# Embedding, local and full attention, then top-two mixture of experts

A Trainium2 kernel in raw Bass, and a series of changes to it. Each change is traced through the code, then its result is given.

The kernel runs eight attention stages, local and full for each of four batches, listed in `STAGES`; each stage is a loop of sixteen units, each unit two half slots. TensorE computes score rows, transposed scores, projections and expert products; VectorE takes row maxima and adds results into `h`; ScalarE does exponentials and copies out of PSUM; GpSimd masks, gathers and scatters; the sync queue moves data. Projections, transposes and expert products share the two PSUM banks `R`, handed out in job order by `claim`, while `SC`, `ST` and `OB` serve scores and attention output. Batches 0 and 1 route their rows through sorted expert tiles, and batches 2 and 3 run every expert densely. Every crossing between engines, and each reuse of a ring slot, is ordered by a counting semaphore whose target is a constant or is computed from stage, unit or job number.

## The inputs

The reference program's inputs, by name, type and shape:

~~~text
x: int32 [4, 512]
L0_tok_W: float32 [50257, 256]
L0_attn_Wq: float32 [256, 256]
L0_attn_bq: float32 [256]
L0_attn_Wk: float32 [256, 256]
L0_attn_bk: float32 [256]
L0_attn_Wv: float32 [256, 256]
L0_attn_bv: float32 [256]
L0_attn_Wo: float32 [256, 256]
L0_attn_bo: float32 [256]
L0_ffn_W_qkv: float32 [256, 768]
L0_ffn_b_qkv: float32 [768]
L0_ffn_W_gate: float32 [256, 8]
L0_ffn_b_gate: float32 [8]
L0_ffn_W_experts: float32 [8, 256, 256]
L0_ffn_b_experts: float32 [8, 256]
~~~

## The kernel

This version passes the check below. Parts that the changes do not touch are left out, as marked.

~~~python
from contextlib import ExitStack
import numpy as np
import concourse.bass as bass
from concourse import mybir
F32 = mybir.dt.float32
BF16 = mybir.dt.bfloat16
I32 = mybir.dt.int32
U32 = mybir.dt.uint32
ALU = mybir.AluOpType
ACT = mybir.ActivationFunctionType
AX = mybir.AxisListType
P = 128
B = 4
T = 512
NT = T // P
D = 256
NC = D // P
H = 16
HD = D // H
G = 4
GH = H // G
E = 8
TOP_K = 2
PARTS = 3
PRODUCTS = (((0, 1), (0, 2)), ((1, 0), (1, 1)), ((0, 0), (2, 0)))
THIRDS = len(PRODUCTS)
NB = 2 * THIRDS
SHIFT_ROW = NB * HD
KROWS = SHIFT_ROW + 2
VW = 32
VSTRIDE = 20
VCOLS = (H - 1) * VSTRIDE + VW
UNITS = G * NT
EPS = 1e-5
NEG = -1.0e38
SCALE = float(HD) ** -0.5
TWO_ONES = float(np.array([0x3F803F80], np.uint32).view(np.float32)[0])
LOCAL, FULL = 0, 1
LEAD = (7, 6)
TILES = (2, 4)
MAXIMA = (3, 4)
BANKS = (2, 4)
PV_LAG = (3, 2)
ALONE_FROM = 10
WARM, WARM_X = 6, 17
START_STACK, START_SHIFT = 15, 24
START_HEADS = {20: (0,), 21: (1,), 22: (2,), 23: (3,), 24: (4,), 25: (5, 6)}
STAGES = ((LOCAL, 0), (LOCAL, 1), (LOCAL, 2), (FULL, 0), (LOCAL, 3), (FULL, 1), (FULL, 2), (FULL, 3))
LAST = len(STAGES) - 1
STAGE = {kb: s for s, kb in enumerate(STAGES)}
START = -1
TOGETHER = tuple(kind == LOCAL or b == B - 1 for kind, b in STAGES)
PREPS = {
    START: (("local", 1, 11), ("local", 0, 0)),
    0: (("local", 1, -15), ("local", 2, 1)),
    1: (("out", 0, 0), ("full", 0, 9)),
    2: (("full", 0, -23), ("out", 1, 0), ("local", 3, 9)),
    3: (("out", 2, 0), ("full", 1, 1)),
# ... lines 59 to 63 left out
START_SLOTS, VS_ONES = 26, 5
HALF_SLOTS = 2 * UNITS
X_STEP = (6, 7)
Q_STEPS = {"first": (9, 10, 11, 12), "second": (10, 11, 14, 16), "later": (9, 11, 13, 15)}
V_STEPS = {"first": (13, 14), "second": (19, 21), LOCAL: (10, 12), FULL: (8, 8, 9, 10)}
GATE_STEP, COMB_STEP, EB_STEP = 10, 22, (25, 27)
SPLIT_STEP = 20
BIAS_PRODUCTS = ((0, 0), (0, 1), (0, 2), (1, 0), (1, 1), (2, 0))
BIAS_ROWS = E + 1
STACK_ROWS = len(BIAS_PRODUCTS) * E + PARTS
BO_SLOT = 5
AO_STEP, WO_STEP = (2, 6), (8, 9)
GATE_STEPS, DENSE_GATE_STEPS = 13, 9
READ_LATER = ("q", "ex", "dx", "o", "eb", "route")
SPARSE = 2
PAIR_TILES = SPARSE * NT
EXPERT_TILES = 2 * PAIR_TILES + E
TILE_JOBS = EXPERT_TILES // 2
BLOCKS = 2 * NT * 2
ROUTE_STEPS = 13
SCATTER_STEP = 4
DENSE_JOBS = 2 * E
W_RING, X_RING, Y_RING = 5, 3, 2
KEEP_STEP = 3
LOAD_STEP, W_STEP, DENSE_W_STEP, STORE_STEP, ADD_STEP = -5, -3, -4, 4, 6
EX_BEFORE = {2: 0, 0: DENSE_JOBS, 3: DENSE_JOBS + TILE_JOBS}
W_BEFORE = {2: 0, 0: E, 3: E + EXPERT_TILES}
def at(b, per_batch, k):
    return b * per_batch + k
def summed_before(per_stage):
    return [sum(per_stage[STAGES[i][0]] for i in range(s)) for s in range(len(STAGES) + 1)]
ROWS_BEFORE = summed_before([H * n for n in TILES])
MAXIMA_BEFORE = summed_before([H * n for n in MAXIMA])
SCORES_BEFORE = summed_before([UNITS * n for n in BANKS])
V_BEFORE = summed_before([len(V_STEPS[kind]) for kind in (LOCAL, FULL)])
MASKS_BEFORE = summed_before([UNITS, 0])
# ... lines 100 to 103 left out
def maxima_up_to(s, k):
    return MAXIMA_BEFORE[s] + (k + 1 if STAGES[s][0] == FULL else k + 1 + k // 2 + 1)
def maxima_up_to_row(r):
    s = next(i for i in range(len(STAGES)) if ROWS_BEFORE[i] <= r < ROWS_BEFORE[i + 1])
    return maxima_up_to(s, r - ROWS_BEFORE[s])
def rows_beside(s, u):
    kind = STAGES[s][0]
    head = u + LEAD[kind]
    if head < H:
        return [(s, TILES[kind] * head + i) for i in range(TILES[kind])]
    if s == LAST:
        return []
    after = STAGES[s + 1][0]
    first, end = (-(-TILES[after] * LEAD[after] * (head - H + j) // LEAD[kind]) for j in (0, 1))
    return [(s + 1, k) for k in range(first, end)]
def gate_step_no(b, k):
    return GATE_STEPS * min(b, SPARSE) + DENSE_GATE_STEPS * max(b - SPARSE, 0) + k
# ... lines 121 to 126 left out
def begun(s, t):
    per = BANKS[STAGES[s][0]]
    return SCORES_BEFORE[s] + per * (t // 2) + per // 2 * (t % 2) + 1
def first_rows(t):
    return [(0, TILES[LOCAL] * head + i) for head in START_HEADS.get(t, ()) for i in range(TILES[LOCAL])]
def units_times_v(s, u):
    if u == 0:
        return [(s - 1, j) for j in range(UNITS - 1 - TOGETHER[s - 1], UNITS)] if s > 0 else []
    if not TOGETHER[s] or s == LAST and u > ALONE_FROM:
        return [(s, u - 1)]
    first = u - PV_LAG[STAGES[s][0]]
    return [(s, first), (s, first + 1)] if first >= 0 and first % 2 == 0 else []
def shift_turned(s, u):
    if u % 4 == 2 and (u < 12 or s < LAST):
        return G * s + u // 4 + 1
    return None
def shift_half(s, u):
    return 1 if u == 14 and FULL in (STAGES[s][0], STAGES[min(s + 1, LAST)][0]) else STAGES[s][0]
def output_turned(s, u):
# ... lines 146 to 150 left out
    return None
def q_step(p):
    return Q_STEPS[("first", "second")[p] if p < 2 else "later"]
def v_step(p):
    return V_STEPS[("first", "second")[p] if p < 2 else STAGES[p][0]]
def prep_jobs(what, b, step):
# ... lines 157 to 196 left out
JOBS = all_jobs()
JOB = {job: n for n, job in enumerate(JOBS)}
def tower(nc, x, tok_w, wq, bq, wk, bk, wv, bv, wo, bo, wqkv, bqkv, wg, bg, wexp, bexp, out):
    with ExitStack() as ctx:
        def sb(name, shape, dt=F32):
            return ctx.enter_context(nc.sbuf_tensor(name, shape, dt))
        def sem(name):
            return ctx.enter_context(nc.semaphore(name))
# ... lines 205 to 210 left out
        AOT = xT_local
# ... lines 212 to 230 left out
        QS = [sb(f"QS{k}", [P, H, T], BF16) for k in (0, 1)]
        KS = [sb(f"KS{k}", [P, H, T], BF16) for k in (0, 1)]
        VS = [sb(f"VS{k}", [P, NT, VCOLS]) for k in range(3)]
        prob = sb("prob", [P, 2, GH, T])
        prob_local = prob[:, :, :, :].rearrange("p s i (a w) -> p s a i w", a=2)
        OT = sb("OT", [P, T])
        AO = sb("AO", [P, NT, D])
        AF = AO
# ... lines 239 to 297 left out
        SC = [ctx.enter_context(nc.psum_tensor(f"SC{i}", [P, T], F32)) for i in (0, 1)]
        ST = [ctx.enter_context(nc.psum_tensor(f"ST{i}", [P, T], F32)) for i in range(3)]
        OB = ctx.enter_context(nc.psum_tensor("OB", [P, T], F32))
        R = [ctx.enter_context(nc.psum_tensor(f"R{i}", [P, T], F32)) for i in (0, 1)]
        x_sorted = nc.dram_tensor("x_sorted", [EXPERT_TILES * P, D], F32).ap()
        y_sorted = nc.dram_tensor("y_sorted", [EXPERT_TILES * P, D], F32).ap()
        scratch = [nc.dram_tensor(f"scratch{s}", [4, HD, PARTS, 8, T], BF16).ap() for s in range(len(STAGES))]
# ... lines 305 to 384 left out
        QK_LOADS, OTHER_LOADS = 8, 12
        STACK_PIECES = 2 * THIRDS
        STACK_LOADS = 16 * STACK_PIECES
        STACK_SLOT = 2
        block = ctx.enter_context(nc.Block())
        def bank_of(job):
            return R[JOB[job] % 2]
        def xT_of(p):
            kind, b = STAGES[p]
            return xT_local if kind == LOCAL else xT_full[b % 2]
        def xn_of(p):
            kind, b = STAGES[p]
            return xn_local if kind == LOCAL or b >= SPARSE else xn_full[b]
        def dense_no(b, e):
            return at(b - SPARSE, E, e)
        def shift_row(s, g, j):
            row = QS[s % 2][SHIFT_ROW + j:SHIFT_ROW + j + 1, g * GH:(g + 1) * GH, :]
            return row.rearrange("o i (t c) -> o (i t) c", c=P)
        def ring_count(n, ring):
            return 16 * (n // ring + 1)
# ... lines 405 to 418 left out
        def _(sp):
# ... lines 420 to 486 left out
            def zero_sorted(j):
                sp.dma_start(x_sorted[j * P:(j + 1) * P, :], ys[0][:, 0, :]).then_inc(s_filled, 16)
# ... lines 489 to 497 left out
            def store_outputs(i):
                sp.wait_ge(s_ys, i + 1)
                sp.dma_start(y_sorted[2 * i * P:2 * (i + 1) * P, :].rearrange("(j p) d -> p j d", p=P),
                             ys[i % Y_RING][:, :, :]).then_inc(s_stored[i % Y_RING], 16)
            def load_weights(b, e):
                n = W_BEFORE[b] + e
                if n == 0:
                    sp.wait_ge(s_qk_ps, at(STAGE[LOCAL, B - 1], 4, 4))
                    sp.wait_ge(s_v_ps, V_BEFORE[STAGE[LOCAL, B - 1] + 1])
                if n >= W_RING:
                    sp.wait_ge(s_ex_ps, last_bank(n - W_RING) + 1)
                sp.dma_start(w_exp[n % W_RING][:, :, :], wexp[e].rearrange("(c p) n -> p c n", p=P))\
                    .then_inc(s_w_dense[dense_no(b, e) % W_RING], 16)
# ... lines 511 to 544 left out
            for m in range(2):
                sp.wait_ge(s_written[m], 32 * PARTS * len(STAGES))
            for k in range(Y_RING):
                sp.wait_ge(s_stored[k], ring_count(TILE_JOBS - Y_RING + k, Y_RING))
            sp.wait_ge(s_out, 16 * (B + 1))
        @block.gpsimd
        def _(pool):
            pool.memset(minus_half[:, :], -0.5).then_inc(s_zero, 1)
            pool.memset(eps[:, :], EPS).then_inc(s_zero, 1)
            pool.memset(ident[:, :], 0.0).then_inc(s_zero, 1)
            pool.memset(ident_bf[:, :], 0.0).then_inc(s_zero, 1)
            pool.memset(mask_q[:, :], 0.0).then_inc(s_zero, 1)
            pool.memset(before[:, :, :], 1.0).then_inc(s_zero, 1)
            def gather(b, first=0, end=NT):
                for t in range(b * NT + first, b * NT + end):
                    pool.indirect_dma_start(
                        h[:, t, :], None, tok_w,
                        bass.IndirectOffsetOnAxis(ap=ids[:, t:t + 1].bitcast(U32), axis=0),
                    ).then_inc(s_rows[b], 16)
            pool.wait_ge(s_ids, 16)
            gather(0)
            pool.wait_ge(s_zero, 6)
            for m in (ident, ident_bf):
                pool.affine_select(out=m[:, :], in_=m[:, :], compare_op=ALU.not_equal, fill=1.0, base=0,
# ... lines 569 to 573 left out
            gather(1, 0, NT // 2)
            def expert_constants():
                pool.iota(tile_int[:, :], [[1, EXPERT_TILES]], base=0, channel_multiplier=0).then_inc(s_iota, 1)
                pool.iota(row_int[:, :], [[0, 1]], base=0, channel_multiplier=1).then_inc(s_iota, 1)
                pool.memset(ys[0][:, 0, :], 0.0).then_inc(s_iota, 1)
                pool.memset(ones_bf[:, :], 1.0).then_inc(s_no, 1)
                pool.memset(comb_ones, 1.0).then_inc(s_zero, 1)
                pool.wait_ge(s_iota, 3)
                pool.tensor_copy(tile_no[:, :], tile_int[:, :]).then_inc(s_no, 1)
                pool.tensor_copy(row_no[:, :], row_int[:, :]).then_inc(s_no, 1)
                pool.wait_ge(s_no, 3)
                pool.tensor_scalar(tile_slot[:, :], tile_no[:, :], float(P), None, ALU.mult).then_inc(s_no, 1)
                pool.affine_select(out=tri[:, :], in_=ones_bf[:, :], compare_op=ALU.is_gt, fill=0.0, base=0,
                                   pattern=[[1, P]], channel_multiplier=-1).then_inc(s_no, 1)
            def sort_rows(n):
                b, t, k = n // (NT * TOP_K), n // TOP_K % NT, n % TOP_K
                if n == 0:
                    pool.wait_ge(s_filled, 16 * EXPERT_TILES)
                    pool.wait_ge(s_route, 8)
                pool.indirect_dma_start(
                    x_sorted, bass.IndirectOffsetOnAxis(ap=slots[:, b * NT + t, k:k + 1].bitcast(U32), axis=0),
                    xn_of(STAGE[FULL, b])[:, t, :], None).then_inc(s_sorted[b], 16)
            def gather_weights(j):
                n = W_BEFORE[0] + j
                if j == 0:
                    pool.wait_ge(s_route, 13)
                pool.wait_ge(s_ex_ps, last_bank(n - W_RING) + 1)
                pool.indirect_dma_start(
                    w_exp[n % W_RING][:, :, :].rearrange("p c n -> p (c n)"), None,
# ... lines 603 to 605 left out
            def gather_output(n, k):
                if n == 0 and k == 0:
# ... lines 608 to 611 left out
                    for j in range(Y_RING):
                        pool.wait_ge(s_stored[j], ring_count(TILE_JOBS - Y_RING + j, Y_RING))
                if n >= len(y) and k == 0:
                    pool.wait_ge(s_moe, 2 * (n - len(y) + 1))
                pool.indirect_dma_start(
                    y[n % len(y)][:, k, :], None, y_sorted,
                    bass.IndirectOffsetOnAxis(ap=slots[:, n, k:k + 1].bitcast(U32), axis=0),
                ).then_inc(s_y[n % len(y)], 16)
            def inv_std(p):
                pool.wait_ge(s_mv, at(p, 2, 2))
                pool.tensor_tensor(var_eps[:, :], var[:, :], eps[:, :], ALU.add).then_inc(s_eps, 1)
                pool.wait_ge(s_eps, p + 1)
                pool.tensor_tensor(rstd[:, :], var_eps[:, :], minus_half[:, :], ALU.pow).then_inc(s_rstd, 1)
                if p >= 2:
                    pool.wait_ge(s_rstd, p + 1)
                    pool.tensor_tensor(offset[:, :], neg_mean[:, :], rstd[:, :], ALU.mult).then_inc(s_offset, 1)
            def third_part(p, i):
                pool.wait_ge(s_part2, at(p, 4, i + 1))
                pool.tensor_tensor(parts[:, i, 2, :], rest[:, i % 2, :], parts[:, i, 1, :],
                                   ALU.subtract).then_inc(s_part3, 1)
            def add_bo(n):
                if n == 0:
                    pool.wait_ge(s_bo, 1)
                if n % NT == 0:
                    pool.wait_ge(s_xn, at(STAGE[LOCAL, n // NT], NT, NT))
                pool.tensor_tensor(h[:, n, :], h[:, n, :], o_bias[:, :], ALU.add).then_inc(s_hb, 1)
            def mask(s, u):
                pool.wait_ge(s_prob, SCORES_BEFORE[s] + BANKS[LOCAL] * (u + 1))
                own = prob_local[:, u % 2, u // 2 % 2, :, 0:P]
                pool.affine_select(out=own, in_=own, compare_op=ALU.is_ge, fill=0.0, base=0,
                                   pattern=[[0, GH], [1, P]], channel_multiplier=-1).then_inc(s_masked, 1)
            def split_biases():
                pool.wait_ge(s_w2, 16 * OTHER_LOADS)
                pool.tensor_copy(bias_parts[:, 0, :], exp_bias).then_inc(s_bias_parts, 1)
                pool.wait_ge(s_bias_parts, 1)
                pool.tensor_tensor(bias_rest, exp_bias, bias_parts[:, 0, :], ALU.subtract)\
                    .then_inc(s_bias_parts, 1)
                pool.wait_ge(s_bias_parts, 2)
                pool.tensor_copy(bias_parts[:, 1, :], bias_rest).then_inc(s_bias_parts, 1)
                pool.wait_ge(s_bias_parts, 3)
                pool.tensor_tensor(bias_parts[:, 2, :], bias_rest, bias_parts[:, 1, :], ALU.subtract)\
                    .then_inc(s_bias_parts, 1)
            def split_comb(b):
                n = at(b, 4, 0)
                pool.wait_ge(s_comb, b + 1)
                if b > 0:
                    pool.wait_ge(s_comb_ps, b)
                rows = comb[b % 2][:, :, :]
                pool.tensor_copy(comb_parts[:, :, 0:3, :], rows.unsqueeze(2).to_broadcast([P, NT, 3, E]))\
                    .then_inc(s_comb_parts, 1)
                pool.wait_ge(s_comb_parts, n + 1)
                pool.tensor_tensor(comb_rest[:, :, :], rows, comb_parts[:, :, 0, :], ALU.subtract)\
                    .then_inc(s_comb_parts, 1)
                pool.wait_ge(s_comb_parts, n + 2)
                pool.tensor_copy(comb_parts[:, :, 3:5, :], comb_rest[:, :, :].unsqueeze(2).to_broadcast([P, NT, 2, E]))\
                    .then_inc(s_comb_parts, 1)
                pool.wait_ge(s_comb_parts, n + 3)
                pool.tensor_tensor(comb_parts[:, :, 5, :], comb_rest[:, :, :], comb_parts[:, :, 3, :], ALU.subtract)\
                    .then_inc(s_comb_parts, 1)
            def add_attention(b, g):
                pool.wait_ge(s_norm, G * STAGE[FULL, b] + g + 1)
                pool.wait_ge(s_yb, at(b, 2, 2))
                if b >= SPARSE:
                    pool.wait_ge(s_dense, at(b - SPARSE, NT * E, NT * E))
                columns = slice(g * GH * HD, (g + 1) * GH * HD)
                rows = h[:, b * NT:(b + 1) * NT, columns]
                pool.tensor_tensor(rows, rows, AF[:, :, columns], ALU.add).then_inc(s_yadd, 1)
            def prep(what, b, step):
                if what in ("local", "full"):
                    p = STAGE[(LOCAL, FULL)[what == "full"], b]
                    if step == (3 if p == 1 else 1):
                        inv_std(p)
                    for i in range(4):
                        if step == q_step(p)[i] + 3:
                            third_part(p, i)
                    if what == "local" and p > 1 and step == q_step(p)[3] + 4:
                        for t in range(NT):
                            add_bo(b * NT + t)
                    if what == "full" and step == SPLIT_STEP:
                        split_comb(b)
                if what == "route":
                    for n in range(PAIR_TILES * TOP_K):
                        if step == SCATTER_STEP + n:
                            sort_rows(n)
# ... lines 696 to 714 left out
            for s in range(len(STAGES)):
                kind, b = STAGES[s]
                for u in range(UNITS):
                    if kind == LOCAL:
                        mask(s, u)
                    if (s, u) == (0, 4):
                        gather(3)
                    if s == 0 and BO_SLOT <= u < BO_SLOT + 2 * NT:
                        add_bo(u - BO_SLOT)
                    if (s, u) == (0, 12):
                        split_biases()
                    for t in (2 * u, 2 * u + 1):
                        if s >= STAGE[LOCAL, B - 1]:
                            pool.wait_ge(s_st_ps, begun(s, t))
                        for what, c, first in PREPS[s]:
# ... lines 730 to 736 left out
        def _(act):
# ... lines 738 to 744 left out
            def second_part(p, i):
                act.wait_ge(s_rest, at(p, 4, i + 1))
                act.copy(parts[:, i, 1, :], rest[:, i % 2, :]).then_inc(s_part2, 1)
            def norm_apply(p, t):
                kind, b = STAGES[p]
                if t == 0:
                    act.wait_ge(s_offset, p - 1)
                    act.wait_ge(s_x_ps, at(p, NC, 0))
                act.activation(xn_of(p)[:, t, :], h[:, b * NT + t, :], ACT.Identity, bias=offset[:, t:t + 1],
                               scale=rstd[:, t:t + 1]).then_inc(s_xn, 1)
            def copy_x(p, c):
                kind, b = STAGES[p]
                act.wait_ge(s_x_ps, at(p, NC, c + 1))
                if kind == FULL and b > 1:
                    act.wait_ge(s_qk_ps, at(STAGE[FULL, b - 2], 4, 4))
                    act.wait_ge(s_v_ps, V_BEFORE[STAGE[FULL, b - 2] + 1])
                if kind == LOCAL and b == 3:
                    act.wait_ge(s_wo_ps, at(1, 2, 2))
                elif kind == LOCAL and b > 0:
                    act.wait_ge(s_qk_ps, at(p, 4, 0))
                act.copy(xT_of(p)[:, c, :], bank_of(("x", p, c))[:, :]).then_inc(s_xT, 1)
            def store_v(p, j):
                kind = STAGES[p][0]
                act.wait_ge(s_v_ps, V_BEFORE[p] + j + 1)
                if p == 0:
                    act.wait_ge(s_ones, 5)
                if p >= 3:
                    act.wait_ge(s_pv, UNITS * (p - 2))
                bank, tiles = bank_of(("v", p, j)), 1 if kind == FULL else 2
                heads = VS[p % 3][:, tiles * j:tiles * (j + 1), 0:H * VSTRIDE].rearrange("p t (n v) -> p t n v", n=H)
                act.copy(heads[:, :, :, 0:HD],
                         bank[:, 0:tiles * D].rearrange("p (t n d) -> p t n d", t=tiles, n=H)).then_inc(s_v, 1)
                if kind == FULL:
                    if j == 0 and STAGES[p][1] > 0:
                        act.wait_ge(s_gexp, STAGES[p][1])
                    act.copy(logit[:, j, :], bank[:, D:D + E]).then_inc(s_logit, 1)
            def copy_AO(b, c):
                act.wait_ge(s_ao_ps, at(b, NC, c + 1))
                if b in (0, 2):
                    act.wait_ge(s_qk_ps, at(STAGE[LOCAL, b // 2 + 2], 4, 4))
                else:
                    act.wait_ge(s_wo_ps, at(b, 2, 0))
                act.copy(AOT[:, c, :], bank_of(("ao", b, c))[:, :]).then_inc(s_ao, 1)
            def copy_sorted(i):
                act.wait_ge(s_xs_ps, i + 1)
                if i >= 2:
                    act.wait_ge(s_ex_ps, EX_BEFORE[0] + i - 1)
                act.copy(xsT[i % 2][:, :], bank_of(("xs", 0, i))[:, :]).then_inc(s_xsT, 1)
            def keep_outputs(i):
                act.wait_ge(s_ex_ps, EX_BEFORE[0] + i + 1)
                if i == 0:
                    act.wait_ge(s_filled, 16 * EXPERT_TILES)
                if i >= Y_RING:
                    act.wait_ge(s_stored[i % Y_RING], ring_count(i - Y_RING, Y_RING))
                act.copy(ys[i % Y_RING][:, :, :],
                         bank_of(("ex", 0, i))[:, :].rearrange("p (j d) -> p j d", j=2)).then_inc(s_ys, 1)
            def copy_shift(group):
                act.wait_ge(s_shT_ps, group + 1)
                if group > 0:
                    act.wait_ge(s_shrow, 32 * group)
                turned = bank_of(("shift", group, 0))[:, :].bitcast(BF16)
                act.copy(shiftT[:, :], turned[0:2 * GH * NT, 0:P]).then_inc(s_shT, 1)
            def copy_OT(group):
                act.wait_ge(s_pv, NT * (group + 1))
                if group > 0:
                    act.wait_ge(s_OT_ps, group)
                act.copy(OT[:, :], OB[:, :]).then_inc(s_OT, 1)
            def exps(s, u, e):
                kind = STAGES[s][0]
# ... lines 814 to 829 left out
            def prep(what, b, step):
                if what in ("local", "full"):
# ... lines 832 to 841 left out
                    if what == "full" and step == GATE_STEP + 1:
                        act.wait_ge(s_gs, gate_step_no(b, 3))
                        act.activation(gexp[:, :, :], logit[:, :, :], ACT.Exp).then_inc(s_gexp, 1)
                    for i in range(4):
                        if step == q_step(p)[i] + (1 if p == 0 else 2):
# ... lines 847 to 850 left out
                    if what == "full" and step == COMB_STEP:
                        act.wait_ge(s_comb_ps, b + 1)
                        if b > 0:
                            act.wait_ge(s_eb_ps, at(b, 2, 0))
                        turned = bank_of(("comb", b, 0))[:, :].bitcast(BF16)
                        act.copy(combT[:, :], turned[0:STACK_ROWS, 0:T]).then_inc(s_combT, 1)
                if what == "out":
                    for c in range(NC):
                        if step == AO_STEP[c]:
                            copy_AO(b, c)
                if what == "experts":
                    for i in range(TILE_JOBS):
                        if step == 2 * i:
                            copy_sorted(i)
                        if step == KEEP_STEP + 2 * i:
                            keep_outputs(i)
            act.wait_ge(s_zero, 2)
            act.activation(first_exp[:, :], eps[:, :], ACT.Exp)
            act.wait_ge(s_w, 16 * QK_LOADS)
            for t in range(START_SLOTS):
                if t == START_STACK:
                    for third in range(THIRDS):
# ... lines 873 to 903 left out
        def _(dve):
# ... lines 905 to 911 left out
            def mean_var(p):
# ... lines 913 to 915 left out
                if p > 2:
                    dve.wait_ge(s_xn, at(p, NT, 0))
                dve.tensor_tensor(neg_mean[:, :], mean_e, mean_o, ALU.add).then_inc(s_join, 1)
                dve.tensor_tensor(var[:, :], sq_e, sq_o, ALU.add).then_inc(s_join, 1)
                dve.wait_ge(s_join, at(p, 4, 3))
                dve.scalar_tensor_tensor(out=apart[:, :], in0=apart[:, :], scalar=0.25, in1=apart[:, :],
                                         op0=ALU.mult, op1=ALU.mult).then_inc(s_join, 1)
                dve.tensor_scalar(neg_mean[:, :], neg_mean[:, :], -0.5, None, ALU.mult).then_inc(s_mv, 1)
                dve.wait_ge(s_join, at(p, 4, 4))
                dve.scalar_tensor_tensor(out=var[:, :], in0=var[:, :], scalar=1.0 / D, in1=apart[:, :],
                                         op0=ALU.mult, op1=ALU.add).then_inc(s_mv, 1)
            def norm_apply(p, t):
                b = STAGES[p][1]
                if t == 0:
                    dve.wait_ge(s_rstd, p + 1)
                    if p > 0:
                        dve.wait_ge(s_x_ps, at(p, NC, 0))
                dve.tensor_scalar(xn_of(p)[:, t, :], h[:, b * NT + t, :], neg_mean[:, t:t + 1], rstd[:, t:t + 1],
                                  ALU.add, ALU.mult).then_inc(s_xn, 1)
            def leave_rest(p, i):
                kind = STAGES[p][0]
                dve.wait_ge(s_part1, at(p, 4, i + 1))
                if 4 * p + i >= 2:
                    dve.wait_ge(s_part3, at(p, 4, i - 1))
                dve.scalar_tensor_tensor(out=rest[:, i % 2, :], in0=bank_of(("q", p, i))[:, :],
                                         scalar=qk_bias[kind][:, i % 2, i // 2:i // 2 + 1],
                                         in1=parts[:, i, 0, :], op0=ALU.add, op1=ALU.subtract)\
                    .then_inc(s_rest, 1)
            def complete_bo():
                dve.wait_ge(s_w, 16 * QK_LOADS)
                dve.wait_ge(s_bo_ps, 1)
                dve.tensor_tensor(o_bias[:, :], bank_of(("bo", 0, 0))[:, 0:D], o_bias[:, :], ALU.add).then_inc(s_bo, 1)
            def maxima(s, k):
                kind = STAGES[s][0]
                n = TILES[kind]
# ... lines 951 to 997 left out
            def add_projected(b, j):
                dve.wait_ge(s_hb, at(b, NT, NT))
                dve.wait_ge(s_wo_ps, at(b, 2, j + 1))
                rows = h[:, b * NT + 2 * j:b * NT + 2 * j + 2, :]
                dve.tensor_tensor(rows, bank_of(("wo", b, j))[:, :].rearrange("p (t n) -> p t n", t=2), rows,
                                  ALU.add).then_inc(s_h2, 1)
            def gate_step(b, ins, k):
                ins.then_inc(s_gs, 1)
                dve.wait_ge(s_gs, gate_step_no(b, k))
            def gate_logits(b):
                dve.wait_ge(s_logit, at(b, NT, NT))
# ... lines 1009 to 1013 left out
            def gate_weights(b, quarter):
# ... lines 1015 to 1030 left out
                if quarter == 3:
# ... lines 1032 to 1034 left out
                    dve.tensor_tensor(comb[b % 2][:, :, :], chosen[:, :, :],
                                      grec[:, :].unsqueeze(2).to_broadcast([P, NT, E]), ALU.mult).then_inc(s_comb, 1)
                if quarter == 4 and b < SPARSE:
                    tiles = slice(b * NT, (b + 1) * NT)
# ... lines 1039 to 1047 left out
            def route_step(ins, k):
                ins.then_inc(s_route, 1)
                dve.wait_ge(s_route, k)
# ... lines 1051 to 1078 left out
                route_step(dve.tensor_scalar(w_rows[:, :], tile_row[:, :], row_no[:, 0:1], None, ALU.add), 13)
            def add_biases(b, j):
                dve.wait_ge(s_eb_ps, at(b, 2, j + 1))
                rows = h[:, b * NT + 2 * j:b * NT + 2 * j + 2, :]
                dve.tensor_tensor(rows, bank_of(("eb", b, j))[:, :].rearrange("p (t n) -> p t n", t=2), rows,
                                  ALU.add).then_inc(s_yb, 1)
            def add_expert(b, i):
                e, first = i // 2, i % 2 * 2
                dve.wait_ge(s_ex_ps, EX_BEFORE[b] + i + 1)
                if e == 0:
                    dve.wait_ge(s_yb, at(b, 2, first // 2 + 1))
                    dve.wait_ge(s_comb, b + 1)
                else:
                    dve.wait_ge(s_dense, at(b - SPARSE, NT * E, 2 * (i - 2) + 2))
                for t in (first, first + 1):
                    rows = h[:, b * NT + t, :]
                    dve.scalar_tensor_tensor(out=rows, in0=bank_of(("dx", b, i))[:, t % 2 * D:(t % 2 + 1) * D],
                                             scalar=comb[b % 2][:, t, e:e + 1], in1=rows,
                                             op0=ALU.mult, op1=ALU.add).then_inc(s_dense, 1)
            def add_outputs(b, t):
                n = b * NT + t
                dve.wait_ge(s_yadd, at(b, G, G))
                dve.wait_ge(s_yb, at(b, 2, 2))
                dve.wait_ge(s_y[n % len(y)], 2 * ring_count(n, len(y)))
                rows = h[:, n, :]
                for k in range(TOP_K):
                    if k > 0:
                        dve.wait_ge(s_moe, 2 * n + k)
                    dve.scalar_tensor_tensor(out=rows, in0=y[n % len(y)][:, k, :],
                                             scalar=weight[:, n, k:k + 1], in1=rows,
                                             op0=ALU.mult, op1=ALU.add).then_inc(s_moe, 1)
            def prep(what, b, step):
                if what in ("local", "full"):
# ... lines 1112 to 1138 left out
            def half_slot(s, t, rows):
                for name, of, i in half_slot_jobs(s, t - 1):
                    if name == "q":
                        leave_rest(of, i)
                    if name == "o":
                        normalise(of)
                    if name == "bo":
                        complete_bo()
                    if name == "eb":
                        add_biases(of, i)
                    if name == "dx":
                        add_expert(of, i)
                    if name == "route":
                        expert_blocks()
                for step in rows:
                    maxima(*step)
                for what, b, first in PREPS[s]:
                    prep(what, b, t - first)
            def set_ones(k):
                dve.memset(KS[k][SHIFT_ROW:KROWS, :, :].bitcast(F32), TWO_ONES).then_inc(s_ones, 1)
# ... lines 1159 to 1178 left out
            normalise(G * len(STAGES) - 1)
            dve.wait_ge(s_norm, G * len(STAGES))
            dve.wait_ge(s_yadd, G * B - 1)
            columns = slice((G - 1) * GH * HD, D)
            rows = h[:, (B - 1) * NT:B * NT, columns]
            dve.tensor_tensor(rows, rows, AF[:, :, columns], ALU.add).then_inc(s_yadd, 1)
        @block.tensor
        def _(pe):
            def claim(job):
                n = JOB[job]
                if n >= 2:
# ... lines 1190 to 1194 left out
                    if name == "bo":
                        pe.wait_ge(s_bo, 1)
                    if name == "x":
                        pe.wait_ge(s_xT, at(of, NC, i + 1))
                    if name == "q":
                        pe.wait_ge(s_rest, at(of, 4, i + 1))
                    if name == "v":
                        pe.wait_ge(s_v, V_BEFORE[of] + i + 1)
                        if STAGES[of][0] == FULL:
                            pe.wait_ge(s_logit, at(STAGES[of][1], NT, i + 1))
# ... lines 1205 to 1216 left out
                    if name == "ex":
                        pe.wait_ge(s_ys, i + 1)
                    if name == "dx":
                        pe.wait_ge(s_dense, at(of - SPARSE, NT * E, 2 * (i + 1)))
                return bank_of(job)
            def keep_warm(n):
                for _ in range(n):
                    pe.matmul(OB[:, 0:D], ident[:, :], w_q[:, 0, :], start=True, stop=True)
            def turn_x(p, c):
                bank = claim(("x", p, c))
                for t in range(NT):
                    pe.wait_ge(s_xn, at(p, NT, t + 1))
                    mm = pe.transpose(bank[:, t * P:(t + 1) * P], xn_of(p)[:, t, c * P:(c + 1) * P], ident[:, :])
                mm.then_inc(s_x_ps, 1)
# ... lines 1231 to 1352 left out
            def half_slot(s, t, rows):
                rows = list(rows)
                def between():
                    while rows:
                        row_scores(*rows.pop(0))
                for n, (name, of, i) in enumerate(half_slot_jobs(s, t)):
                    if n == 2:
                        between()
                    if name == "shift":
                        turn_shift(of)
                    if name == "o":
                        turn_O(of)
                    if name == "bo":
                        project_bv()
                    if name == "x":
                        turn_x(of, i)
                    if name == "q":
                        project_qk(of, i, between)
                    if name == "v":
                        project_v(of, i, between)
                    if name == "ao":
                        turn_AO(of, i)
                    if name == "wo":
                        project_out(of, i, between)
                    if name == "comb":
                        turn_comb(of)
                    if name == "eb":
                        expert_bias(of, i)
                    if name == "route":
                        count_rows()
                    if name == "xs":
                        turn_sorted(i)
                    if name == "ex":
                        expert(i, between)
                    if name == "dx":
                        dense_expert(of, i, between)
                between()
            def row_scores(s, k):
                kind = STAGES[s][0]
                n = TILES[kind]
                head, i = k // n, k % n
                r = ROWS_BEFORE[s] + k
                if r >= 2:
                    pe.wait_ge(s_max, maxima_up_to_row(r - 2))
                if s == 0 and head % GH == 0 and i == 0:
                    pe.wait_ge(s_first[head // GH], STACK_LOADS)
                if s > 0 and head % 8 == 0 and i == 0:
                    pe.wait_ge(s_stacked[s % 2][head // 8], STACK_LOADS * ((s + 1) // 2))
                bank, Q, K = SC[r % 2], QS[s % 2], KS[s % 2]
                if kind == FULL:
                    pe.matmul(bank[:, :], Q[0:SHIFT_ROW, head, i * P:(i + 1) * P], K[0:SHIFT_ROW, head, :],
                              start=True, stop=True).then_inc(s_sc_ps, 1)
                    return
                for w in (2 * i, 2 * i + 1):
                    first, last = window_columns(w)
                    pe.matmul(bank[:, first:last], Q[0:SHIFT_ROW, head, w * P:(w + 1) * P],
                              K[0:SHIFT_ROW, head, max(w - 1, 0) * P:(w + 1) * P],
                              start=(w % 2 == 0), stop=False, skip_group_check=True)
                own = bank[:, :].rearrange("p (w k) -> p w k", w=2)[:, :, (i > 0) * P:((i > 0) + 1) * P]
                pe.matmul(own, ident_bf[:, :], mask_q[:, :].unsqueeze(1).to_broadcast([P, 2, P]), start=False,
                          stop=True, skip_group_check=True).then_inc(s_sc_ps, 1)
            def scores(s, u, e):
                kind = STAGES[s][0]
                g, kt = u // NT, u % NT
                n = SCORES_BEFORE[s] + BANKS[kind] * u + e
                if kt == 0 and e == 0:
                    pe.wait_ge(s_shrow, 32 * (G * s + g + 1))
                if n >= 3:
                    pe.wait_ge(s_prob, n - 2)
                keys, bank, Q, K = slice(kt * P, (kt + 1) * P), ST[n % 3], QS[s % 2], KS[s % 2]
                if kind == FULL:
                    mm = pe.matmul(bank[:, :], K[0:KROWS, g * GH + e, keys], Q[0:KROWS, g * GH + e, :],
                                   start=True, stop=True)
                else:
                    w = 2 * P if kt < NT - 1 else P
                    for i in range(2):
                        head = g * GH + 2 * e + i
                        mm = pe.matmul(bank[:, i * 2 * P:i * 2 * P + w], K[0:KROWS, head, keys],
                                       Q[0:KROWS, head, kt * P:kt * P + w], start=(i == 0), stop=(i == 1),
                                       skip_group_check=True)
                mm.then_inc(s_st_ps, 1)
            def times_v(s, u):
                kind = STAGES[s][0]
                g, kt = u // NT, u % NT
                if kind == LOCAL:
                    pe.wait_ge(s_masked, MASKS_BEFORE[s] + u + 1)
                else:
                    pe.wait_ge(s_prob, SCORES_BEFORE[s] + BANKS[FULL] * (u + 1))
                if kind == FULL and u < NT or u in (0, 2):
                    pe.wait_ge(s_v, V_BEFORE[s] + (u if kind == FULL else u // 2) + 1)
                if kt == 0 and G * s + g > 0:
                    pe.wait_ge(s_OT, G * s + g)
                w = 2 * P if kt < NT - 1 else P
                columns = slice(0, T) if kind == FULL else slice(kt * P, kt * P + w)
                for i in range(GH):
                    p_of = prob[:, u % 2, i, :] if kind == FULL else prob_local[:, u % 2, u // 2 % 2, i, 0:w]
                    v = (g * GH + i) * VSTRIDE
                    mm = pe.matmul(OB[VW * i:VW * (i + 1), columns], VS[s % 3][:, kt, v:v + VW], p_of,
                                   start=(kt == 0), stop=(kt == NT - 1), skip_group_check=True)
                mm.then_inc(s_pv, 1)
            def slot(s, u):
                kind = STAGES[s][0]
                rows = rows_beside(s, u)
                quarters = [rows[i * len(rows) // 4:(i + 1) * len(rows) // 4] for i in range(4)]
                per = BANKS[kind] // 2
                units = units_times_v(s, u)
                for e in range(per):
                    scores(s, u, e)
                for step in quarters[0]:
                    row_scores(*step)
                early = kind == FULL and len(units) == 2
                if early:
                    scores(s, u, per)
                    for step in units:
                        times_v(*step)
                half_slot(s, 2 * u, quarters[1])
                for e in range(per + early, 2 * per):
                    scores(s, u, e)
                for step in quarters[2]:
                    row_scores(*step)
                if not early:
                    for step in units:
                        times_v(*step)
                half_slot(s, 2 * u + 1, quarters[3])
            pe.wait_ge(s_const, 4)
            pe.wait_ge(s_w, 16 * QK_LOADS)
            keep_warm(WARM)
            for t in range(START_SLOTS):
                if t == WARM_X:
                    keep_warm(2)
                half_slot(START, t, first_rows(t))
# ... lines 1484 to 1490 left out
_INS = ['x', 'L0_tok_W', 'L0_attn_Wq', 'L0_attn_bq', 'L0_attn_Wk', 'L0_attn_bk', 'L0_attn_Wv', 'L0_attn_bv',
        'L0_attn_Wo', 'L0_attn_bo', 'L0_ffn_W_qkv', 'L0_ffn_b_qkv', 'L0_ffn_W_gate', 'L0_ffn_b_gate',
        'L0_ffn_W_experts', 'L0_ffn_b_experts']
def kernel(**inputs):
# ... lines 1495 to 1498 left out
    for name in _INS:
# ... lines 1500 to 1504 left out
        args.append(nc.dram_tensor(f"in_{name}", a.shape, mybir.dt.from_np(a.dtype), kind="ExternalInput").ap())
    out = nc.dram_tensor("out", (B, T, D), F32, kind="ExternalOutput").ap()
# ... lines 1507 to 1510 left out
~~~

## The check

Each version is built for the chip and then run in the instruction-level simulator with its race detector on. The run must end, and the outputs must be finite and agree with the reference within bounds. A version can fail by a data race (a PSUM bank conflict among them), a semaphore race, a deadlock, NaN or inf, wrong values, a read of memory that it has not written, or a refusal by the build. The simulator fills memory that was never written with NaN and refuses most reads of bytes that still belong to an earlier tile.

## Change 1, to the kernel above

~~~diff
--- before.py
+++ after.py
@@ -40,8 +40,7 @@
 TILES = (2, 4)
 MAXIMA = (3, 4)
 BANKS = (2, 4)
-PV_LAG = (3, 2)
-ALONE_FROM = 10
+PV_LAG = (2, 1)
 WARM, WARM_X = 6, 17
 START_STACK, START_SHIFT = 15, 24
 START_HEADS = {20: (0,), 21: (1,), 22: (2,), 23: (3,), 24: (4,), 25: (5, 6)}
@@ -49,7 +48,6 @@
 LAST = len(STAGES) - 1
 STAGE = {kb: s for s, kb in enumerate(STAGES)}
 START = -1
-TOGETHER = tuple(kind == LOCAL or b == B - 1 for kind, b in STAGES)
 PREPS = {
     START: (("local", 1, 11), ("local", 0, 0)),
     0: (("local", 1, -15), ("local", 2, 1)),
@@ -84,7 +82,6 @@
 SCATTER_STEP = 4
 DENSE_JOBS = 2 * E
 W_RING, X_RING, Y_RING = 5, 3, 2
-KEEP_STEP = 3
 LOAD_STEP, W_STEP, DENSE_W_STEP, STORE_STEP, ADD_STEP = -5, -3, -4, 4, 6
 EX_BEFORE = {2: 0, 0: DENSE_JOBS, 3: DENSE_JOBS + TILE_JOBS}
 W_BEFORE = {2: 0, 0: E, 3: E + EXPERT_TILES}
@@ -130,12 +127,12 @@
 def first_rows(t):
     return [(0, TILES[LOCAL] * head + i) for head in START_HEADS.get(t, ()) for i in range(TILES[LOCAL])]
 def units_times_v(s, u):
-    if u == 0:
-        return [(s - 1, j) for j in range(UNITS - 1 - TOGETHER[s - 1], UNITS)] if s > 0 else []
-    if not TOGETHER[s] or s == LAST and u > ALONE_FROM:
-        return [(s, u - 1)]
-    first = u - PV_LAG[STAGES[s][0]]
-    return [(s, first), (s, first + 1)] if first >= 0 and first % 2 == 0 else []
+    units = []
+    if u == 0 and s > 0:
+        units.append((s - 1, UNITS - 1))
+    if PV_LAG[STAGES[s][0]] <= u < UNITS:
+        units.append((s, u - PV_LAG[STAGES[s][0]]))
+    return units
 def shift_turned(s, u):
     if u % 4 == 2 and (u < 12 or s < LAST):
         return G * s + u // 4 + 1
@@ -790,14 +787,6 @@
                 if i >= 2:
                     act.wait_ge(s_ex_ps, EX_BEFORE[0] + i - 1)
                 act.copy(xsT[i % 2][:, :], bank_of(("xs", 0, i))[:, :]).then_inc(s_xsT, 1)
-            def keep_outputs(i):
-                act.wait_ge(s_ex_ps, EX_BEFORE[0] + i + 1)
-                if i == 0:
-                    act.wait_ge(s_filled, 16 * EXPERT_TILES)
-                if i >= Y_RING:
-                    act.wait_ge(s_stored[i % Y_RING], ring_count(i - Y_RING, Y_RING))
-                act.copy(ys[i % Y_RING][:, :, :],
-                         bank_of(("ex", 0, i))[:, :].rearrange("p (j d) -> p j d", j=2)).then_inc(s_ys, 1)
             def copy_shift(group):
                 act.wait_ge(s_shT_ps, group + 1)
                 if group > 0:
@@ -854,6 +843,9 @@
                             act.wait_ge(s_eb_ps, at(b, 2, 0))
                         turned = bank_of(("comb", b, 0))[:, :].bitcast(BF16)
                         act.copy(combT[:, :], turned[0:STACK_ROWS, 0:T]).then_inc(s_combT, 1)
+                    for j, first in enumerate(v_step(p)):
+                        if step == first:
+                            store_v(p, j)
                 if what == "out":
                     for c in range(NC):
                         if step == AO_STEP[c]:
@@ -862,8 +854,6 @@
                     for i in range(TILE_JOBS):
                         if step == 2 * i:
                             copy_sorted(i)
-                        if step == KEEP_STEP + 2 * i:
-                            keep_outputs(i)
             act.wait_ge(s_zero, 2)
             act.activation(first_exp[:, :], eps[:, :], ACT.Exp)
             act.wait_ge(s_w, 16 * QK_LOADS)
@@ -941,6 +931,10 @@
                                          scalar=qk_bias[kind][:, i % 2, i // 2:i // 2 + 1],
                                          in1=parts[:, i, 0, :], op0=ALU.add, op1=ALU.subtract)\
                     .then_inc(s_rest, 1)
+            def store_logits(p, j):
+                dve.wait_ge(s_v_ps, V_BEFORE[p] + j + 1)
+                dve.tensor_tensor(logit[:, j, :], bank_of(("v", p, j))[:, D:D + E], gate_bias[:, :], ALU.add)\
+                    .then_inc(s_gs, 1)
             def complete_bo():
                 dve.wait_ge(s_w, 16 * QK_LOADS)
                 dve.wait_ge(s_bo_ps, 1)
@@ -1082,6 +1076,14 @@
                 rows = h[:, b * NT + 2 * j:b * NT + 2 * j + 2, :]
                 dve.tensor_tensor(rows, bank_of(("eb", b, j))[:, :].rearrange("p (t n) -> p t n", t=2), rows,
                                   ALU.add).then_inc(s_yb, 1)
+            def keep_outputs(i):
+                dve.wait_ge(s_ex_ps, EX_BEFORE[0] + i + 1)
+                if i == 0:
+                    dve.wait_ge(s_filled, 16 * EXPERT_TILES)
+                if i >= Y_RING:
+                    dve.wait_ge(s_stored[i % Y_RING], ring_count(i - Y_RING, Y_RING))
+                dve.tensor_copy(ys[i % Y_RING][:, :, :],
+                                bank_of(("ex", 0, i))[:, :].rearrange("p (j d) -> p j d", j=2)).then_inc(s_ys, 1)
             def add_expert(b, i):
                 e, first = i // 2, i % 2 * 2
                 dve.wait_ge(s_ex_ps, EX_BEFORE[b] + i + 1)
@@ -1146,6 +1148,8 @@
                         complete_bo()
                     if name == "eb":
                         add_biases(of, i)
+                    if name == "ex":
+                        keep_outputs(i)
                     if name == "dx":
                         add_expert(of, i)
                     if name == "route":
@@ -1455,25 +1459,20 @@
                 rows = rows_beside(s, u)
                 quarters = [rows[i * len(rows) // 4:(i + 1) * len(rows) // 4] for i in range(4)]
                 per = BANKS[kind] // 2
-                units = units_times_v(s, u)
                 for e in range(per):
                     scores(s, u, e)
                 for step in quarters[0]:
                     row_scores(*step)
-                early = kind == FULL and len(units) == 2
-                if early:
-                    scores(s, u, per)
-                    for step in units:
-                        times_v(*step)
                 half_slot(s, 2 * u, quarters[1])
-                for e in range(per + early, 2 * per):
+                for e in range(per, 2 * per):
                     scores(s, u, e)
                 for step in quarters[2]:
                     row_scores(*step)
-                if not early:
-                    for step in units:
-                        times_v(*step)
+                for step in units_times_v(s, u):
+                    times_v(*step)
                 half_slot(s, 2 * u + 1, quarters[3])
+                if kind == LOCAL and u == UNITS - 1:
+                    times_v(s, u - 1)
             pe.wait_ge(s_const, 4)
             pe.wait_ge(s_w, 16 * QK_LOADS)
             keep_warm(WARM)
~~~

The change moves `keep_outputs` from ScalarE to VectorE, adds `store_v` calls at `v_step` to ScalarE's `prep`, defines `store_logits`, and issues `times_v` one unit at a time with a shorter `PV_LAG`. Two things are to be checked: whether `store_v` runs exactly once per `(p, j)`, keeping `s_v` and `s_logit` in step, and whether the new `times_v` order satisfies every wait on `s_pv`.

`store_v(p, j)` copies a "v" bank into `VS[p % 3]` and adds one to `s_v`. The counts fit one call per pair: `V_BEFORE` grows by `len(V_STEPS[kind])`, 2 or 4 a stage. The kernel above passes with `times_v` waiting on these counts and reading `VS`, so it already makes each call, and the diff deletes none. The new loop in `prep` makes each call again.

For p = 0, j = 0 both copies write tiles 0:2 of `VS[0]`. The second call waits for `s_v_ps` at 1 and `s_ones` at 5, both already met; neither counts the first copy's completion. On ScalarE a shared queue gives issue order only, so the two writes race on `VS[0]`. Beyond that, `s_v` can read 2 with piece 1 not stored, and `claim` may release the bank under the second copy. Those need a later unit or job; the duplicate write is met first.

The `times_v` order leaves out no unit and repeats none: local units 0 to 13 at u = 2 to 15, then 14, then 15 in the next stage; full units 0 to 14, then 15. `s_pv` gains 16 a stage, ascending.

Verdict: it fails with a data race.

Result: the version failed with a data race.

~~~text
RaceCondition: Single-core race (core 0)
WRITE(VS0) without proper synchronization with prior op WRITE(VS0) which is Activation instruction #11, but this WRITE is only synchronized with Activation instructions through #10.
Prior Instruction I-1640 : ACT TensorCopy wait:S[ones_set]>=5 out=[dt.float32@VS0_set:[[1328, 128], [332, 2], [20, 16], [1, 16]]] in=[dt.float32@R0_set:[[512, 128], [1, 512]]]  update:S[v]++1
Current Instruction I-1645 : ACT TensorCopy wait:S[ones_set]>=5 out=[dt.float32@VS0_set:[[1328, 128], [332, 2], [20, 16], [1, 16]]] in=[dt.float32@R0_set:[[512, 128], [1, 512]]]  update:S[v]++1
~~~

## Change 2, to the kernel above

~~~diff
--- before.py
+++ after.py
@@ -84,7 +84,6 @@
 SCATTER_STEP = 4
 DENSE_JOBS = 2 * E
 W_RING, X_RING, Y_RING = 5, 3, 2
-KEEP_STEP = 3
 LOAD_STEP, W_STEP, DENSE_W_STEP, STORE_STEP, ADD_STEP = -5, -3, -4, 4, 6
 EX_BEFORE = {2: 0, 0: DENSE_JOBS, 3: DENSE_JOBS + TILE_JOBS}
 W_BEFORE = {2: 0, 0: E, 3: E + EXPERT_TILES}
@@ -790,14 +789,6 @@
                 if i >= 2:
                     act.wait_ge(s_ex_ps, EX_BEFORE[0] + i - 1)
                 act.copy(xsT[i % 2][:, :], bank_of(("xs", 0, i))[:, :]).then_inc(s_xsT, 1)
-            def keep_outputs(i):
-                act.wait_ge(s_ex_ps, EX_BEFORE[0] + i + 1)
-                if i == 0:
-                    act.wait_ge(s_filled, 16 * EXPERT_TILES)
-                if i >= Y_RING:
-                    act.wait_ge(s_stored[i % Y_RING], ring_count(i - Y_RING, Y_RING))
-                act.copy(ys[i % Y_RING][:, :, :],
-                         bank_of(("ex", 0, i))[:, :].rearrange("p (j d) -> p j d", j=2)).then_inc(s_ys, 1)
             def copy_shift(group):
                 act.wait_ge(s_shT_ps, group + 1)
                 if group > 0:
@@ -862,8 +853,6 @@
                     for i in range(TILE_JOBS):
                         if step == 2 * i:
                             copy_sorted(i)
-                        if step == KEEP_STEP + 2 * i:
-                            keep_outputs(i)
             act.wait_ge(s_zero, 2)
             act.activation(first_exp[:, :], eps[:, :], ACT.Exp)
             act.wait_ge(s_w, 16 * QK_LOADS)
@@ -1082,6 +1071,14 @@
                 rows = h[:, b * NT + 2 * j:b * NT + 2 * j + 2, :]
                 dve.tensor_tensor(rows, bank_of(("eb", b, j))[:, :].rearrange("p (t n) -> p t n", t=2), rows,
                                   ALU.add).then_inc(s_yb, 1)
+            def keep_outputs(i):
+                dve.wait_ge(s_ex_ps, EX_BEFORE[0] + i + 1)
+                if i == 0:
+                    dve.wait_ge(s_filled, 16 * EXPERT_TILES)
+                if i >= Y_RING:
+                    dve.wait_ge(s_stored[i % Y_RING], ring_count(i - Y_RING, Y_RING))
+                dve.tensor_copy(ys[i % Y_RING][:, :, :],
+                                bank_of(("ex", 0, i))[:, :].rearrange("p (j d) -> p j d", j=2)).then_inc(s_ys, 1)
             def add_expert(b, i):
                 e, first = i // 2, i % 2 * 2
                 dve.wait_ge(s_ex_ps, EX_BEFORE[b] + i + 1)
@@ -1146,6 +1143,8 @@
                         complete_bo()
                     if name == "eb":
                         add_biases(of, i)
+                    if name == "ex":
+                        keep_outputs(i)
                     if name == "dx":
                         add_expert(of, i)
                     if name == "route":
~~~

The change moves `keep_outputs` from ScalarE's `prep`, where `KEEP_STEP` placed it, to VectorE's `half_slot`, run for each `"ex"` job. Two things are to be checked: whether VectorE's in-order wait on `s_ex_ps` never blocks work that TensorE needs to reach that `expert` job, and whether each `ys` slot is rewritten only after the `s_filled` and `s_stored` counts cover its earlier reads.

TensorE's `half_slot` walks `half_slot_jobs(s, t)` and calls `expert(i, between)`; VectorE's walks `half_slot_jobs(s, t - 1)`, so `keep_outputs(i)` stands one half slot behind its expert. It waits for `s_ex_ps` at `EX_BEFORE[0] + i + 1`, which is 17 + i, after batch 2's sixteen "dx" banks. `copy_sorted(i)` on ScalarE needs `s_xs_ps` at i + 1 and, from i = 2, `s_ex_ps` at 15 + i, expert i - 2; `gather_weights` on GpSimd needs `s_route` and `s_ex_ps`. TensorE's wait on the copy, `pe.wait_ge(s_ys, i + 1)` in `claim`, belongs to a later job reusing `R[JOB[job] % 2]`. `leave_rest` and `add_expert` already stand at this place in VectorE's order, behind TensorE jobs issued with the same `between`, so the row maxima that such a job needs come before it. Expert i precedes its copy in each of these chains, and none closes into a circle.

`zero_sorted` reads `ys[0][:, 0, :]` in 24 DMAs of 16 counts; copy 0 waits for `s_filled` at 384, all of them. Copy 1 takes `ys[1]`. From i = 2, `ring_count(i - Y_RING, Y_RING)` on the slot's own `s_stored` asks for 16 at i = 2 and 3, up to 80 at 10 and 11, which includes store i - 2. That store needs `s_ys` at i - 1, supplied by earlier VectorE copies. Each slot is rewritten only after its reads.

Verdict: it passes the check.

Result: the version passed the check.

## Change 3, on top of change 2

~~~diff
--- before.py
+++ after.py
@@ -576,7 +576,6 @@
                 pool.iota(row_int[:, :], [[0, 1]], base=0, channel_multiplier=1).then_inc(s_iota, 1)
                 pool.memset(ys[0][:, 0, :], 0.0).then_inc(s_iota, 1)
                 pool.memset(ones_bf[:, :], 1.0).then_inc(s_no, 1)
-                pool.memset(comb_ones, 1.0).then_inc(s_zero, 1)
                 pool.wait_ge(s_iota, 3)
                 pool.tensor_copy(tile_no[:, :], tile_int[:, :]).then_inc(s_no, 1)
                 pool.tensor_copy(row_no[:, :], row_int[:, :]).then_inc(s_no, 1)
@@ -621,19 +620,15 @@
                 pool.tensor_tensor(var_eps[:, :], var[:, :], eps[:, :], ALU.add).then_inc(s_eps, 1)
                 pool.wait_ge(s_eps, p + 1)
                 pool.tensor_tensor(rstd[:, :], var_eps[:, :], minus_half[:, :], ALU.pow).then_inc(s_rstd, 1)
-                if p >= 2:
-                    pool.wait_ge(s_rstd, p + 1)
-                    pool.tensor_tensor(offset[:, :], neg_mean[:, :], rstd[:, :], ALU.mult).then_inc(s_offset, 1)
             def third_part(p, i):
                 pool.wait_ge(s_part2, at(p, 4, i + 1))
                 pool.tensor_tensor(parts[:, i, 2, :], rest[:, i % 2, :], parts[:, i, 1, :],
                                    ALU.subtract).then_inc(s_part3, 1)
-            def add_bo(n):
-                if n == 0:
-                    pool.wait_ge(s_bo, 1)
-                if n % NT == 0:
-                    pool.wait_ge(s_xn, at(STAGE[LOCAL, n // NT], NT, NT))
-                pool.tensor_tensor(h[:, n, :], h[:, n, :], o_bias[:, :], ALU.add).then_inc(s_hb, 1)
+            def add_bo(b):
+                pool.wait_ge(s_xn, at(STAGE[LOCAL, b], NT, NT))
+                for t in range(NT):
+                    pool.tensor_tensor(h[:, b * NT + t, :], h[:, b * NT + t, :], o_bias[:, :], ALU.add)\
+                        .then_inc(s_hb, 1)
             def mask(s, u):
                 pool.wait_ge(s_prob, SCORES_BEFORE[s] + BANKS[LOCAL] * (u + 1))
                 own = prob_local[:, u % 2, u // 2 % 2, :, 0:P]
@@ -683,9 +678,8 @@
                     for i in range(4):
                         if step == q_step(p)[i] + 3:
                             third_part(p, i)
-                    if what == "local" and p > 1 and step == q_step(p)[3] + 4:
-                        for t in range(NT):
-                            add_bo(b * NT + t)
+                    if what == "local" and step == (24 if p == 0 else q_step(p)[3] + 4):
+                        add_bo(b)
                     if what == "full" and step == SPLIT_STEP:
                         split_comb(b)
                 if what == "route":
@@ -718,8 +712,6 @@
                         mask(s, u)
                     if (s, u) == (0, 4):
                         gather(3)
-                    if s == 0 and BO_SLOT <= u < BO_SLOT + 2 * NT:
-                        add_bo(u - BO_SLOT)
                     if (s, u) == (0, 12):
                         split_biases()
                     for t in (2 * u, 2 * u + 1):
~~~

The change removes GpSimd's `comb_ones` memset and its `offset` product, and makes `add_bo` work per batch, at new steps and without its `s_bo` wait. Two things are to be checked: whether `s_offset` still reaches the count ScalarE's `norm_apply` waits for, with `offset` written, and whether `complete_bo` has finished `o_bias` before the first `add_bo` reads it.

ScalarE's `norm_apply` begins with `act.wait_ge(s_offset, p - 1)`. In the version it starts from, `inv_std` adds one for every p from 2, so stage p finds exactly p - 1. The diff deletes that product and its increment: at p = 2 the wait for 1 finds 0. This is a fault, but a parked queue ends the run only once nothing else can move, and `complete_bo` waits for `s_w` and `s_bo_ps`, not `s_offset`.

`complete_bo` rewrites `o_bias` in place on VectorE, adding the "bo" bank, then raises `s_bo`. `PREPS[START]` holds `("local", 0, 0)`, so step 24 of p = 0 is half slot 24 of the 26 `START_SLOTS`. There `add_bo(0)` waits only for `s_xn` at 4 and reads `o_bias` for t = 0 to 3. In the version it starts from, the first add stood at u = 5 of stage 0, behind `s_bo`.

The reads no longer wait for the write, and the write waits for no count of `s_hb`. The four reads and the rewrite race on `o_bias`; a read that comes first gives batch 0 the bias without the projected term.

Verdict: it fails with a data race.

Result: the version failed with a data race.

~~~text
RaceCondition: Single-core race (core 0)
WRITE(o_bias) without proper synchronization with prior op READ(o_bias) which is Pool instruction #48, but this WRITE is only synchronized with Pool instructions through #44.
Prior Instruction I-943 :  PL TensorTensor out=[dt.float32@h_set+768:[[4096, 128], [1, 256]]] in=[dt.float32@h_set+768:[[4096, 128], [1, 256]], dt.float32@o_bias_set:[[256, 128], [1, 256]]] op=AluOpType.add  update:S[bo_added]++1
Current Instruction I-3222 : DVE TensorTensor wait:S[bv_projected]>=1 out=[dt.float32@o_bias_set:[[256, 128], [1, 256]]] in=[dt.float32@R0_set:[[512, 128], [1, 256]], dt.float32@o_bias_set:[[256, 128], [1, 256]]] op=AluOpType.add  update:S[bo_complete]++1
~~~

## Change 4, on top of change 2

~~~diff
--- before.py
+++ after.py
@@ -40,8 +40,7 @@
 TILES = (2, 4)
 MAXIMA = (3, 4)
 BANKS = (2, 4)
-PV_LAG = (3, 2)
-ALONE_FROM = 10
+PV_LAG = (2, 1)
 WARM, WARM_X = 6, 17
 START_STACK, START_SHIFT = 15, 24
 START_HEADS = {20: (0,), 21: (1,), 22: (2,), 23: (3,), 24: (4,), 25: (5, 6)}
@@ -49,7 +48,6 @@
 LAST = len(STAGES) - 1
 STAGE = {kb: s for s, kb in enumerate(STAGES)}
 START = -1
-TOGETHER = tuple(kind == LOCAL or b == B - 1 for kind, b in STAGES)
 PREPS = {
     START: (("local", 1, 11), ("local", 0, 0)),
     0: (("local", 1, -15), ("local", 2, 1)),
@@ -129,12 +127,12 @@
 def first_rows(t):
     return [(0, TILES[LOCAL] * head + i) for head in START_HEADS.get(t, ()) for i in range(TILES[LOCAL])]
 def units_times_v(s, u):
-    if u == 0:
-        return [(s - 1, j) for j in range(UNITS - 1 - TOGETHER[s - 1], UNITS)] if s > 0 else []
-    if not TOGETHER[s] or s == LAST and u > ALONE_FROM:
-        return [(s, u - 1)]
-    first = u - PV_LAG[STAGES[s][0]]
-    return [(s, first), (s, first + 1)] if first >= 0 and first % 2 == 0 else []
+    units = []
+    if u == 0 and s > 0:
+        units.append((s - 1, UNITS - 1))
+    if PV_LAG[STAGES[s][0]] <= u < UNITS:
+        units.append((s, u - PV_LAG[STAGES[s][0]]))
+    return units
 def shift_turned(s, u):
     if u % 4 == 2 and (u < 12 or s < LAST):
         return G * s + u // 4 + 1
@@ -621,19 +619,15 @@
                 pool.tensor_tensor(var_eps[:, :], var[:, :], eps[:, :], ALU.add).then_inc(s_eps, 1)
                 pool.wait_ge(s_eps, p + 1)
                 pool.tensor_tensor(rstd[:, :], var_eps[:, :], minus_half[:, :], ALU.pow).then_inc(s_rstd, 1)
-                if p >= 2:
-                    pool.wait_ge(s_rstd, p + 1)
-                    pool.tensor_tensor(offset[:, :], neg_mean[:, :], rstd[:, :], ALU.mult).then_inc(s_offset, 1)
             def third_part(p, i):
                 pool.wait_ge(s_part2, at(p, 4, i + 1))
                 pool.tensor_tensor(parts[:, i, 2, :], rest[:, i % 2, :], parts[:, i, 1, :],
                                    ALU.subtract).then_inc(s_part3, 1)
-            def add_bo(n):
-                if n == 0:
-                    pool.wait_ge(s_bo, 1)
-                if n % NT == 0:
-                    pool.wait_ge(s_xn, at(STAGE[LOCAL, n // NT], NT, NT))
-                pool.tensor_tensor(h[:, n, :], h[:, n, :], o_bias[:, :], ALU.add).then_inc(s_hb, 1)
+            def add_bo(b):
+                pool.wait_ge(s_xn, at(STAGE[LOCAL, b], NT, NT))
+                for t in range(NT):
+                    pool.tensor_tensor(h[:, b * NT + t, :], h[:, b * NT + t, :], o_bias[:, :], ALU.add)\
+                        .then_inc(s_hb, 1)
             def mask(s, u):
                 pool.wait_ge(s_prob, SCORES_BEFORE[s] + BANKS[LOCAL] * (u + 1))
                 own = prob_local[:, u % 2, u // 2 % 2, :, 0:P]
@@ -683,9 +677,8 @@
                     for i in range(4):
                         if step == q_step(p)[i] + 3:
                             third_part(p, i)
-                    if what == "local" and p > 1 and step == q_step(p)[3] + 4:
-                        for t in range(NT):
-                            add_bo(b * NT + t)
+                    if what == "local" and step == (24 if p == 0 else q_step(p)[3] + 4):
+                        add_bo(b)
                     if what == "full" and step == SPLIT_STEP:
                         split_comb(b)
                 if what == "route":
@@ -718,8 +711,6 @@
                         mask(s, u)
                     if (s, u) == (0, 4):
                         gather(3)
-                    if s == 0 and BO_SLOT <= u < BO_SLOT + 2 * NT:
-                        add_bo(u - BO_SLOT)
                     if (s, u) == (0, 12):
                         split_biases()
                     for t in (2 * u, 2 * u + 1):
@@ -1454,25 +1445,20 @@
                 rows = rows_beside(s, u)
                 quarters = [rows[i * len(rows) // 4:(i + 1) * len(rows) // 4] for i in range(4)]
                 per = BANKS[kind] // 2
-                units = units_times_v(s, u)
                 for e in range(per):
                     scores(s, u, e)
                 for step in quarters[0]:
                     row_scores(*step)
-                early = kind == FULL and len(units) == 2
-                if early:
-                    scores(s, u, per)
-                    for step in units:
-                        times_v(*step)
                 half_slot(s, 2 * u, quarters[1])
-                for e in range(per + early, 2 * per):
+                for e in range(per, 2 * per):
                     scores(s, u, e)
                 for step in quarters[2]:
                     row_scores(*step)
-                if not early:
-                    for step in units:
-                        times_v(*step)
+                for step in units_times_v(s, u):
+                    times_v(*step)
                 half_slot(s, 2 * u + 1, quarters[3])
+                if kind == LOCAL and u == UNITS - 1:
+                    times_v(s, u - 1)
             pe.wait_ge(s_const, 4)
             pe.wait_ge(s_w, 16 * QK_LOADS)
             keep_warm(WARM)
~~~

The change issues `times_v` one unit at a time with a shorter `PV_LAG`, removes GpSimd's `offset` product, and makes `add_bo` work per batch, at new steps and without its `s_bo` wait. Two things are to be checked: whether `s_offset` reaches the count that ScalarE's `norm_apply` waits for, and whether `o_bias` is complete before the first `add_bo` reads it.

The deleted line in `inv_std` raised `s_offset` once for each p from 2, which matched `act.wait_ge(s_offset, p - 1)` in ScalarE's `norm_apply`. With it gone, p = 2 waits for 1 and finds 0, and `offset` loses its product. That wait parks ScalarE; it becomes a deadlock only when every other queue has also stopped, while a race is raised at the offending access.

`o_bias` has a writer on VectorE, `complete_bo`, which adds the "bo" bank to it in place after `s_w` and `s_bo_ps`. Its reader is GpSimd's `add_bo`. For p = 0 the new call is at step 24, and `("local", 0, 0)` in `PREPS[START]` puts that in the prologue of 26 half slots. `add_bo(0)` waits for `s_xn` at 4, a count of normalised tiles, and makes four reads. Without `s_bo` they do not follow the write, and `complete_bo` has no wait on `s_hb`, which counts them. Neither direction is ordered, so `o_bias` is raced.

The `times_v` order is whole: local units 0 to 13, then 14, then 15 at the next stage; full units 0 to 14, then 15.

Verdict: it fails with a data race.

Result: the version failed with a data race.

~~~text
RaceCondition: Single-core race (core 0)
WRITE(o_bias) without proper synchronization with prior op READ(o_bias) which is Pool instruction #49, but this WRITE is only synchronized with Pool instructions through #45.
Prior Instruction I-944 :  PL TensorTensor out=[dt.float32@h_set+768:[[4096, 128], [1, 256]]] in=[dt.float32@h_set+768:[[4096, 128], [1, 256]], dt.float32@o_bias_set:[[256, 128], [1, 256]]] op=AluOpType.add  update:S[bo_added]++1
Current Instruction I-3223 : DVE TensorTensor wait:S[bv_projected]>=1 out=[dt.float32@o_bias_set:[[256, 128], [1, 256]]] in=[dt.float32@R0_set:[[512, 128], [1, 256]], dt.float32@o_bias_set:[[256, 128], [1, 256]]] op=AluOpType.add  update:S[bo_complete]++1
~~~
